# A change to a kernel

A Trainium2 kernel in raw Bass. Each change is traced through the code before it is run; then its result is given, and at the end why.

## The inputs

The reference program's inputs, by name, type and shape:

~~~text
x: float32 [8, 384, 32, 32]
L0_conv_ln_w: float32 [384]
L0_conv_ln_b: float32 [384]
L0_conv_in_proj_w: float32 [1536, 384]
L0_conv_conv_w: float32 [768, 3]
L0_conv_conv_b: float32 [768]
L0_conv_x_proj_w: float32 [56, 768]
L0_conv_dt_proj_w: float32 [768, 24]
L0_conv_dt_proj_b: float32 [768]
L0_conv_A_log: float32 [768, 16]
L0_conv_D: float32 [768]
L0_conv_out_proj_w: float32 [384, 768]
L0_conv_mlp_w1: float32 [1536, 384]
L0_conv_mlp_b1: float32 [1536]
L0_conv_mlp_w2: float32 [384, 1536]
L0_conv_mlp_b2: float32 [384]
L1_conv_gate_w: float32 [384, 4]
L1_conv_gate_b: float32 [4]
L1_conv_w1: float32 [4, 384, 384]
L1_conv_b1: float32 [4, 384]
L1_conv_w2: float32 [4, 384, 384]
L1_conv_b2: float32 [4, 384]
~~~

## The kernel

This version passes the check below. Parts that the changes do not touch are left out, as marked.

~~~python
from contextlib import ExitStack
import numpy as np
import concourse.bass as bass
from concourse import mybir
F32 = mybir.dt.float32
ALU = mybir.AluOpType
ACT = mybir.ActivationFunctionType
AX = mybir.AxisListType
P = 128
NB, C, L = 8, 384, 1024
T = 512
HALVES = L // T
NU = NB * HALVES
DI, NS, RANK = 768, 16, 24
NX = RANK + 2 * NS
HID = 4 * C
E, KTOP = 4, 2
KC, KD, KH = C // P, DI // P, HID // P
CH = T // P
G3 = 3
NG = KD // G3
# ... lines 22 to 27 stand in the diff
        self.b, self.half, self.n = b, half, b * HALVES + half
        self.static = isinstance(b, int)
    def ds(self):
        return bass.ds(self.b, 1)
class Event:
    def __init__(self, sem, per_unit, step=1, primed=False):
        self.sem, self.per_unit, self.step = sem, per_unit, step
# ... lines 35 to 37 left out
    def inc_by(self, instruction):
        instruction.then_inc(self.sem, self.step)
    def wait(self, eng, unit, i=None, back=0):
        i = self.per_unit - 1 if i is None else i
        if unit.static and unit.n < back:
            return
        eng.wait_ge(self.sem, unit.n * (self.per_unit * self.step)
                    + (self.base + (i + 1 - back * self.per_unit) * self.step))
def build(nc, a, out):
    with ExitStack() as ctx:
        def sem(name):
            return ctx.enter_context(nc.semaphore(name))
        x_d = a["x"].rearrange("b (k p) l -> b p k l", p=P)
        out_d = out.rearrange("b (k p) l -> b p k l", p=P)
        x1_t = nc.dram_tensor("x1_scratch", (NB, C, L), F32).ap()
        x1_d = x1_t.rearrange("b (k p) l -> b p k l", p=P)
        b_d = nc.dram_tensor("b_rows", (2, NS, T), F32).ap()
# ... lines 55 to 57 left out
        ident = keep("ident", [P, P])
        st1 = keep("st1", [P, NB, HALVES, KC, 6])
        gn0 = keep("gn0", [P, KC, NB, 2])
        eps = keep("eps", [P, 1])
        psum = [ctx.enter_context(nc.psum_tensor(f"bank{i}", [P, BANK], F32)) for i in range(8)]
# ... lines 63 to 66 left out
        self.sem, self.n, self.at = sem, 0, {}
    def add(self, instruction, mark=None):
# ... lines 69 to 78 left out
        for src, dst, mark in ((mv[:, :, :, 0], mean_ps, "mean"), (tmp, var_ps, "var")):
# ... lines 80 to 99 left out
def layer0(nc, outer, a, sem, psum, ident, st1, gn0, eps, x_d, x1_d, b_d):
    with ExitStack() as ctx:
        def sb(name, shape):
            return ctx.enter_context(nc.sbuf_tensor(name, shape, F32))
        w_in = sb("w_in", [P, KC, 2 * DI])
        w_xp = sb("w_xp", [P, KD, NX])
        w_dt = sb("w_dt", [P, DI])
        w_out = sb("w_out", [P, KD, C])
        conv_w = sb("conv_w", [P, KD, 3])
        conv_b = sb("conv_b", [P, KD])
        dt_b = sb("dt_b", [P, KD])
# ... lines 111 to 114 left out
        b_in = sb("b_in", [P, 2 * KD])
        b1 = sb("b1", [P, KH])
        b2 = sb("b2", [P, KC])
        mean_w = sb("mean_w", [P, P])
        wring = sb("wring", [P, 3, 768])
# ... lines 120 to 135 stand in the diff
        vv = sb("vv", [P, 2, G3, T])
        hh = sb("hh", [P, 2, G3, T])
        hl = sb("hl", [P, NS, KD])
        yy = sb("yy", [P, CH, DI])
        group = vv[:, :, :, :].rearrange("p a g t -> p (a g t)")[:, 0:KC * C].rearrange(
            "p (k c) -> p k c", k=KC)
        st0 = da[:, 0, 0, 0:KC * NB * HALVES * 6].rearrange(
# ... lines 143 to 149 stand in the diff
        s_small, s_group, s_big = sem("small"), sem("group"), sem("big")
        s_xs = [sem(f"stat_x{i}") for i in range(4)]
        s_in = sem("w_in_loaded")
        dv = Chain(sem("b1_dve"))
        s_bact, s_bpe = sem("b1_act"), sem("b1_pe")
        with nc.Block() as block:
            @block.vector
            def _(eng):
# ... lines 158 to 219 left out
        def ev(name, per_unit, step=1, primed=False):
            return Event(sem(name), per_unit, step, primed)
        e_bb = [ev(f"b_row{i}", NS // 4, 16) for i in range(4)]
        e_da, e_v, e_scan = ev("dA", SLOTS), ev("v", SLOTS), ev("scanned", SLOTS)
        e_ht, e_mac, e_hl = ev("hT", SLOTS * CH), ev("mac", SLOTS * CH), ev("h_last", SLOTS)
        e_yt, e_yz = ev("yT", KD), ev("y_skip", KD)
        e_zp, e_sz, e_gt = ev("z_proj", KD), ev("silu_z", KD), ev("gated", KD)
# ... lines 227 to 233 stand in the diff
        e_gn, e_mu, e_ce = ev("gn_applied", KC), ev("ln_mean", 1), ev("centred", KC)
        e_sq, e_var, e_rs = ev("squares", KC), ev("ln_var", 1), ev("ln_rstd", 2)
        e_xh = ev("xhat", KC)
        e_xm, e_xe, e_hi = ev("xm_proj", KD), ev("xm_copied", KD), ev("halo_in", 2)
        e_cv, e_hs, e_xc = ev("conv", 3 * KD), ev("halo_saved", 2), ev("xc", KD)
        e_xp, e_db, e_bw = ev("x_proj", 1), ev("dbc", 1), ev("b_stored", 1, 16)
# ... lines 240 to 279 stand in the diff
            n = k // NG
            if n == 0:
                e_bw.wait(eng, u)
            if n >= 4:
                e_v.wait(eng, u, NG * (n - 4) + NG - 1)
            else:
                e_v.wait(eng, u, NG * (n + NS - 4) + NG - 1, back=1)
            e_bb[n % 4].inc_by(eng.dma_start(
                bb[:, n % 4, :], b_d[u.half, n:n + 1, :].to_broadcast([P, T])))
        def scan_pool(eng, u, k):
            n, g = k // NG, k % NG
            if n == 0:
                e_w.wait(eng, u, G3 * g + G3 - 1)
            if g == 0:
                e_bb[n % 4].wait(eng, u, n // 4)
            if k >= 2:
                e_scan.wait(eng, u, k - 2)
# ... lines 297 to 303 stand in the diff
            if n == 0:
                e_dt.wait(eng, u, G3 * g + G3 - 1)
            if k >= 2:
                e_scan.wait(eng, u, k - 2)
            else:
# ... lines 309 to 315 stand in the diff
            n, g = k // NG, k % NG
            e_da.wait(eng, u, k)
            e_v.wait(eng, u, k)
            if k >= 2:
                e_ht.wait(eng, u, CH * (k - 2) + CH - 1)
                e_hl.wait(eng, u, k - 2)
            else:
                e_ht.wait(eng, u, CH * (SLOTS - 2 + k) + CH - 1, back=1)
                e_hl.wait(eng, u, SLOTS - 2 + k, back=1)
            for i in range(G3):
                j = G3 * g + i
                start = hl[:, n, j:j + 1] if u.half else 0.0
                ins = eng.tensor_tensor_scan(hh[:, k % 2, i, :], da[:, k % 2, i, :],
# ... lines 329 to 351 left out
        def scan_pe(eng, u, k):
            e_scan.wait(eng, u, k)
            for c in range(CH):
                if k >= 1:
                    e_mac.wait(eng, u, CH * (k - 1) + c)
                else:
                    e_mac.wait(eng, u, CH * (SLOTS - 1) + c, back=1)
                for i in range(G3):
                    ins = eng.transpose(ht[c][:, i * P:(i + 1) * P],
# ... lines 361 to 407 stand in the diff
                        e_zp.wait(eng, u, q)
                        e_sz.inc_by(eng.activation(hr[:, q % 3, :], bank("Z", q)[:, :], ACT.Silu,
                                                   bias=b_in[:, KD + q:KD + q + 1]))
                def dve(eng):
                    for q in range(j - 2, j + 1):
                        e_sz.wait(eng, u, q)
# ... lines 414 to 716 stand in the diff
                            for q in range(0, 2 * NG, NG):
                                scan_sync(eng, scan, q)
                        if k + 2 * NG < SLOTS and k % NG == 0:
                            scan_sync(eng, scan, k + 2 * NG)
                    if name == "pool":
                        scan_pool(eng, scan, k)
                    if name == "act":
                        scan_act(eng, scan, k)
                    if name == "dve":
# ... lines 726 to 742 stand in the diff
            with eng.Fori(0, NB - 1) as i:
                step(eng, name, scan=Unit(i, 1), posts=Unit(i, 0), pres=Unit(i + 1, 0))
                step(eng, name, scan=Unit(i + 1, 0), posts=Unit(i, 1), pres=Unit(i + 1, 1))
            step(eng, name, scan=Unit(NB - 1, 1), posts=Unit(NB - 1, 0))
            step(eng, name, posts=Unit(NB - 1, 1))
        with nc.Block() as block:
            @block.sync
            def _(eng):
# ... lines 751 to 753 left out
                e_st.wait(eng, Unit(NB - 1, 1))
# ... lines 755 to 766 left out
def layer1(nc, outer, a, sem, psum, ident, st1, eps, x1_d, w_d, out_d):
    with ExitStack() as ctx:
        def sb(name, shape):
            return ctx.enter_context(nc.sbuf_tensor(name, shape, F32))
        w1 = sb("w1e", [P, E, KC, C])
        w2 = sb("w2e", [P, E, KC, C])
        b1 = sb("b1e", [P, E, KC])
# ... lines 774 to 801 left out
        pres = sb("pres", [P, KTOP, E])
# ... lines 803 to 976 left out
        def ev(name, per_unit, step=1):
            return Event(sem(name), per_unit, step)
# ... lines 979 to 988 left out
        def wait_image(event, eng, b, back=0):
# ... lines 990 to 1131 left out
    w_m1 = l0("mlp_w1").reshape(KH // 2, 2, P, KC, P).transpose(0, 4, 1, 3, 2)
    w_m2 = l0("mlp_w2").reshape(KC, P, 2, KH // 2, P).transpose(0, 2, 4, 3, 1)
# ... lines 1134 to 1168 left out
~~~

## The check

Each version is built for the chip and then run in the instruction-level simulator with its race detector on. The run must end, and the outputs must be finite and agree with the reference within bounds. A version can fail by a data race, a semaphore race, a deadlock, NaN or inf, wrong values, a read of memory that it has not written, or a refusal by the build. The simulator fills memory that was never written with NaN and refuses most reads of bytes that still belong to an earlier tile.

## Change 1, to the kernel above

~~~diff
--- before.py
+++ after.py
@@ -22,6 +22,8 @@
 SLOTS = NS * NG
 GN_EPS, LN_EPS = 1e-5, 1e-5
 GN_CH = C // 32
+HH = KH // 2
+DENSE_SLOTS = SLOTS - 1
 BANK = 512
 class Unit:
     def __init__(self, b, half):
@@ -120,16 +122,14 @@
         xn = sb("xn", [P, 2, KC, T])
         xc = sb("xc", [P, 2, KD, T])
         hr = sb("hr", [P, 3, T])
-        tt = sb("tt", [P, KC, T])
         xr = sb("xr", [P, KC, T])
         xm = sb("xm", [P, 3, T + 2])
+        tt = xm[:, :, 0:T]
         halo = sb("halo", [P, KD, 2])
         rstd = sb("rstd", [P, T])
         dbc = sb("dbc", [P, T])
-        spa = sb("spa", [P, 2, T])
-        spb = sb("spb", [P, 2, T])
-        dt = sb("dt", [P, KD, T])
-        wu = sb("wu", [P, KD, T])
+        dt = sb("dt", [P, 2, KD, T])
+        wu = sb("wu", [P, 2, KD, T])
         ct = sb("ct", [P, 2, CH, NS])
         bb = sb("bb", [P, 4, T])
         da = sb("da", [P, 2, G3, T])
@@ -143,7 +143,7 @@
             "p (k b h s) -> p k b h s", k=KC, b=NB, h=HALVES)
         mv0 = da[:, 1, 0, 0:KC * NB * 2].rearrange("p (k b s) -> p k b s", k=KC, b=NB)
         tmp0 = da[:, 1, 1, 0:KC * NB].rearrange("p (k b) -> p k b", k=KC)
-        xs = [xn[:, 0, :, :], xn[:, 1, :, :], tt[:, :, :], xr[:, :, :]]
+        xs = [xn[:, 0, :, :], xn[:, 1, :, :], hr[:, :, :], xr[:, :, :]]
         small = [(conv_w, "conv_w"), (conv_b, "conv_b"), (dt_b, "dt_b"), (d_sk, "D"),
                  (a_neg, "A_log"), (ln_w, "ln_w"), (ln_b, "ln_b"), (b1, "mlp_b1"),
                  (b2, "mlp_b2")]
@@ -227,7 +227,7 @@
         e_op, e_t = ev("out_proj", KC), ev("t_copied", KC)
         e_m1, e_ge, e_m2 = (
             ev("mlp1", KH, primed=True), ev("gelu", KH), ev("mlp2", 2 * KC, primed=True))
-        e_x1, e_bn = ev("x1", KC), ev("x1_stats", KC, primed=True)
+        e_x1, e_bn = ev("x1", 2 * KC), ev("x1_stats", KC, primed=True)
         e_xr, e_st = ev("xr_loaded", 1, 16), ev("x1_stored", 1, 16, primed=True)
         e_ws = [ev(f"mlp_w{i}", 4, 16) for i in range(3)]
         e_xin = ev("x_loaded", 1, 16)
@@ -240,40 +240,41 @@
         e_ct, e_cc = ev("C_T", 1), ev("C_copied", 1)
         e_dp, e_sp = ev("dt_proj", KD), ev("softplus", 4 * KD)
         e_dt, e_w = ev("dt", KD), ev("dt_x", KD)
-        post_list = ([("Y", j, (e_yz, j)) for j in range(KD)]
-                     + [("Z", j, (e_sz, j)) for j in range(KD)]
-                     + [("O", m, (e_t, m)) for m in range(KC)]
-                     + [("M1", m, (e_ge, m)) for m in range(KH)]
-                     + [("M2", m, (e_x1, m)) for m in range(KC)])
-        pre_list = ([("MU", 0, (e_ce, KC - 1)), ("VAR", 0, (e_rs, 0))]
-                    + [("XM", j, (e_xe, j)) for j in range(KD)]
-                    + [("XP", 0, (e_db, 0)), ("CT", 0, (e_cc, 0))]
-                    + [("DT", j, (e_sp, 4 * j + 1)) for j in range(KD)])
-        post_pos = {(s[0], s[1]): i for i, s in enumerate(post_list)}
-        pre_pos = {(s[0], s[1]): i for i, s in enumerate(pre_list)}
+        order = ([("post", "Y", j, (e_yz, j)) for j in range(KD)]
+                 + [("post", "Z", j, (e_sz, j)) for j in range(KD)]
+                 + [("post", "O", m, (e_t, m)) for m in range(KC)]
+                 + [("post", "M1", m, (e_ge, m)) for m in (0, 1)]
+                 + [("pre", "MU", 0, (e_ce, KC - 1))]
+                 + [("post", "M1", m, (e_ge, m)) for m in (2, 3)]
+                 + [("pre", "VAR", 0, (e_rs, 0))]
+                 + [("post", "M1", m, (e_ge, m)) for m in (4, 5)]
+                 + [("post", "M2", m, (e_x1, m)) for m in range(KC)]
+                 + [("post", "M1", m, (e_ge, m)) for m in range(HH, KH)]
+                 + [("post", "M2", m, (e_x1, m)) for m in range(KC, 2 * KC)]
+                 + [("pre", "XM", j, (e_xe, j)) for j in range(KD)]
+                 + [("pre", "XP", 0, (e_db, 0)), ("pre", "CT", 0, (e_cc, 0))]
+                 + [("pre", "DT", j, (e_sp, 4 * j + 1)) for j in range(KD)])
         NDB = 4
-        dense = psum[4:8]
-        ht = psum[0:4]
+        place = {(s[1], s[2]): i for i, s in enumerate(order)}
+        dense, ht = psum[4:8], psum[0:4]
         def bank(name, i):
-            pos = post_pos.get((name, i), pre_pos.get((name, i)))
-            return dense[pos % NDB]
-        def bank_free(eng, unit, name, i):
-            if (name, i) in post_pos:
-                pos, own, other, back = post_pos[(name, i)], post_list, pre_list, -1
-                if unit.static and unit.n >= NU - 1:
-                    other, back = post_list, 1
+            return dense[place[(name, i)] % NDB]
+        def bank_free(eng, units, name, i):
+            pos = place[(name, i)]
+            same = [s for q, s in enumerate(order[:pos]) if q % NDB == pos % NDB and s[0] in units]
+            if same:
+                kind, _, _, (event, at) = same[-1]
+                event.wait(eng, units[kind], at)
+                return
+            if "pre" in units:
+                kind, unit, back = "pre", units["pre"], 1
+            elif units["post"].n + 1 < NU:
+                kind, unit, back = "pre", units["post"], -1
             else:
-                pos, own, other, back = pre_pos[(name, i)], pre_list, post_list, 2
-                if unit.static and unit.n < 2:
-                    other, back = pre_list, 1
-            if pos >= NDB:
-                event, at = own[pos - NDB][2]
-                event.wait(eng, unit, at)
-                return
-            before = [s for q, s in enumerate(other) if q % NDB == pos % NDB]
-            event, at = before[-1][2]
+                kind, unit, back = "post", units["post"], 1
+            same = [s for q, s in enumerate(order) if q % NDB == pos % NDB and s[0] == kind]
+            event, at = same[-1][3]
             event.wait(eng, unit, at, back=back)
-        scan_w = {}
         def scan_sync(eng, u, k):
             if k % NG:
                 return
@@ -297,7 +298,7 @@
             else:
                 e_scan.wait(eng, u, SLOTS - 2 + k, back=1)
             e_v.inc_by(eng.tensor_tensor(
-                vv[:, k % 2, :, :], wu[:, G3 * g:G3 * g + G3, :],
+                vv[:, k % 2, :, :], wu[:, u.half, G3 * g:G3 * g + G3, :],
                 bb[:, n % 4:n % 4 + 1, :].to_broadcast([P, G3, T]), ALU.mult))
         def scan_act(eng, u, k):
             n, g = k // NG, k % NG
@@ -309,7 +310,7 @@
                 e_scan.wait(eng, u, SLOTS - 2 + k, back=1)
             for i in range(G3):
                 j = G3 * g + i
-                ins = eng.activation(da[:, k % 2, i, :], dt[:, j, :], ACT.Exp,
+                ins = eng.activation(da[:, k % 2, i, :], dt[:, u.half, j, :], ACT.Exp,
                                      scale=a_neg[:, j, n:n + 1])
             e_da.inc_by(ins)
         def scan_dve(eng, u, k):
@@ -361,47 +362,51 @@
                                         hh[:, k % 2, i, c * P:(c + 1) * P], ident[:, :])
                 e_ht.inc_by(ins)
         def hid(u, m):
-            if m < KD:
-                return xc[:, u.half, m, :]
-            if m < KD + KC:
-                return xn[:, u.half, m - KD, :]
-            return hr[:, m - KD - KC, :]
+            return hr[:, m - HH, :] if HH <= m < HH + 3 else xc[:, u.half, m % 9, :]
         def stream(q):
-            return a["w_m1"][q] if q < KH // 2 else a["w_m2"][q - KH // 2]
+            h, r = q // 6, q % 6
+            return a["w_m1"][3 * h + r] if r < 3 else a["w_m2"][2 * (r - 3) + h]
         def stream_sync(eng, u, q):
+            h, r = (q - 3) // 6, (q - 3) % 6
             if q < 3:
-                e_m2.wait(eng, u, 2 * KC - 3 + q, back=1)
-            elif q < KH // 2 + 3:
-                e_m1.wait(eng, u, 2 * (q - 3) + 1)
+                e_m2.wait(eng, u, KC + q, back=1)
+            elif r < 3:
+                e_m1.wait(eng, u, HH * h + 2 * r + 1)
             else:
-                e_m2.wait(eng, u, q - 3 - KH // 2)
+                e_m2.wait(eng, u, KC * h + r - 3)
             e_ws[q % 3].inc_by(eng.dma_start(wring[:, q % 3, :], stream(q)))
-        def post(u):
-            st = []
+        def stages_of(units):
+            st = {}
+            u, v = units.get("post"), units.get("pre")
             def y_stage(j):
                 def pe(eng):
                     if j == 0:
                         e_mac.wait(eng, u)
-                    bank_free(eng, u, "Y", j)
+                    bank_free(eng, units, "Y", j)
                     for c in range(CH):
                         ins = eng.transpose(bank("Y", j)[:, c * P:(c + 1) * P],
                                             yy[:, c, j * P:(j + 1) * P], ident[:, :])
                     e_yt.inc_by(ins)
+                    yield 0.5
                 def dve(eng):
                     e_yt.wait(eng, u, j)
                     e_yz.inc_by(eng.scalar_tensor_tensor(
                         out=xc[:, u.half, j, :], in0=xc[:, u.half, j, :],
                         scalar=d_sk[:, j:j + 1], in1=bank("Y", j)[:, :],
                         op0=ALU.mult, op1=ALU.add))
-                return (0.5, {"pe": pe, "dve": dve})
+                st[("Y", j)] = (0.5, {"pe": (0, pe), "dve": (1, dve)})
             def z_stage(j):
                 def pe(eng):
-                    bank_free(eng, u, "Z", j)
+                    bank_free(eng, units, "Z", j)
                     for k in range(KC):
                         ins = eng.matmul(bank("Z", j)[:, :], w_in[:, k, DI + j * P:DI + (j + 1) * P],
                                          xn[:, u.half, k, :], start=(k == 0), stop=(k == KC - 1))
-                    e_zp.inc_by(ins)
+                        if k == KC - 1:
+                            e_zp.inc_by(ins)
+                        yield 1
                 def act(eng):
+                    if j == 2:
+                        last_pre(eng)
                     for q in range(j - 2, j + 1):
                         if q >= 3:
                             e_gt.wait(eng, u, q - 3)
@@ -414,303 +419,337 @@
                         e_yz.wait(eng, u, q)
                         e_gt.inc_by(eng.tensor_tensor(xc[:, u.half, q, :], xc[:, u.half, q, :],
                                                       hr[:, q % 3, :], ALU.mult))
-                return (3, {"pe": pe} | ({"act": act, "dve": dve} if j % 3 == 2 else {}))
+                st[("Z", j)] = (3, {"pe": (0, pe)}
+                                | ({"act": (1, act), "dve": (1, dve)} if j % 3 == 2 else {}))
+            def last_pre(eng):
+                if not (u.static and u.n >= NU - 1):
+                    e_dt.wait(eng, u, back=-1)
             def o_stage(m):
                 def pe(eng):
-                    bank_free(eng, u, "O", m)
+                    bank_free(eng, units, "O", m)
                     e_gt.wait(eng, u)
                     for k in range(KD):
                         ins = eng.matmul(bank("O", m)[:, :], w_out[:, k, m * P:(m + 1) * P],
                                          xc[:, u.half, k, :], start=(k == 0), stop=(k == KD - 1))
-                    e_op.inc_by(ins)
+                        if k == KD - 1:
+                            e_op.inc_by(ins)
+                        yield 1
                 def act(eng):
                     if m == 0:
                         e_m1.wait(eng, u, back=1)
                     e_op.wait(eng, u, m)
                     e_t.inc_by(eng.activation(tt[:, m, :], bank("O", m)[:, :], ACT.Copy))
-                return (6, {"pe": pe, "act": act})
+                st[("O", m)] = (6, {"pe": (0, pe), "act": (1, act)})
             def m1_stage(m):
+                q = m // 2 + (3 if m >= HH else 0)
                 def pe(eng):
-                    bank_free(eng, u, "M1", m)
+                    bank_free(eng, units, "M1", m)
                     if m == 0:
                         e_t.wait(eng, u)
                     if m % 2 == 0:
-                        e_ws[m // 2 % 3].wait(eng, u, m // 2 // 3)
-                    w = wring[:, m // 2 % 3, :].rearrange("p (m k c) -> p m k c", m=2, k=KC)
+                        e_ws[q % 3].wait(eng, u, q // 3)
+                    w = wring[:, q % 3, :].rearrange("p (m k c) -> p m k c", m=2, k=KC)
                     for k in range(KC):
                         ins = eng.matmul(bank("M1", m)[:, :], w[:, m % 2, k, :], tt[:, k, :],
                                          start=(k == 0), stop=(k == KC - 1))
-                    e_m1.inc_by(ins)
+                        if k == KC - 1:
+                            e_m1.inc_by(ins)
+                        yield 1
                 def act(eng):
-                    for q in range(m - 3, m + 1):
-                        e_m1.wait(eng, u, q)
-                        e_ge.inc_by(eng.activation(hid(u, q), bank("M1", q)[:, :], ACT.Gelu,
-                                                   bias=b1[:, q:q + 1]))
-                return (3, {"pe": pe} | ({"act": act} if m % 4 == 3 else {}))
-            def m2_stage(m):
+                    if m == HH + 2 and v:
+                        e_var.wait(eng, v)
+                    if m == KH - 1:
+                        e_m2.wait(eng, u, KC - 1)
+                    for i in range(m - 2, m + 1):
+                        e_m1.wait(eng, u, i)
+                        e_ge.inc_by(eng.activation(hid(u, i), bank("M1", i)[:, :], ACT.Gelu,
+                                                   bias=b1[:, i:i + 1]))
+                st[("M1", m)] = (3, {"pe": (0, pe)} | ({"act": (1, act)} if m % 3 == 2 else {}))
+            def m2_stage(i):
+                h, m = i // KC, i % KC
+                q = 3 + 6 * h + m
                 def pe(eng):
-                    bank_free(eng, u, "M2", m)
-                    for h in range(2):
-                        q = KH // 2 + 2 * m + h
-                        e_ws[q % 3].wait(eng, u, q // 3)
+                    bank_free(eng, units, "M2", i)
+                    e_ws[q % 3].wait(eng, u, q // 3)
+                    w = wring[:, q % 3, :].rearrange("p (k c) -> p k c", k=HH)
+                    for k in range(HH):
                         if m == 0:
-                            e_ge.wait(eng, u, 6 * h + 5)
-                        w = wring[:, q % 3, :].rearrange("p (k c) -> p k c", k=6)
-                        for k in range(6):
-                            ins = eng.matmul(bank("M2", m)[:, :], w[:, k, :], hid(u, 6 * h + k),
-                                             start=(h + k == 0), stop=(h == 1 and k == 5))
-                        e_m2.inc_by(ins)
+                            e_ge.wait(eng, u, HH * h + k)
+                        ins = eng.matmul(bank("M2", i)[:, :], w[:, k, :], hid(u, HH * h + k),
+                                         start=(k == 0), stop=(k == HH - 1))
+                        if k == HH - 1:
+                            e_m2.inc_by(ins)
+                        yield 1
                 def dve(eng):
-                    if m == 0:
+                    if i == 0:
                         e_xr.wait(eng, u)
-                    e_m2.wait(eng, u, 2 * m + 1)
-                    e_x1.inc_by(eng.scalar_tensor_tensor(
-                        out=xr[:, m, :], in0=bank("M2", m)[:, :], scalar=b2[:, m:m + 1],
-                        in1=xr[:, m, :], op0=ALU.add, op1=ALU.add))
+                    e_m2.wait(eng, u, i)
+                    if h == 0:
+                        e_x1.inc_by(eng.scalar_tensor_tensor(
+                            out=xr[:, m, :], in0=bank("M2", i)[:, :], scalar=b2[:, m:m + 1],
+                            in1=xr[:, m, :], op0=ALU.add, op1=ALU.add))
+                        return
                     e_x1.wait(eng, u, m)
+                    e_x1.inc_by(eng.tensor_tensor(xr[:, m, :], xr[:, m, :], bank("M2", i)[:, :],
+                                                  ALU.add))
+                    e_x1.wait(eng, u, i)
                     e_bn.inc_by(eng.bn_stats(
                         st1[:, u.ds(), u.half, m, :].rearrange("p o s -> p (o s)"), xr[:, m, :]))
-                return (12, {"pe": pe, "dve": dve})
-            def dma_stage(q):
+                st[("M2", i)] = (HH, {"pe": (0, pe), "dve": (1, dve)})
+            def load_x():
                 def sync(eng):
-                    stream_sync(eng, u, q)
-                return (0, {"sync": sync})
-            def load_xr():
+                    e_zp.wait(eng, v, back=2)
+                    e_xin.inc_by(eng.dma_start(xn[:, v.half, :, :], x_half(x_d, v)))
+                def dve(eng):
+                    e_xin.wait(eng, v)
+                    for k in range(KC):
+                        s = [gn0[:, k, v.ds(), i] for i in range(2)]
+                        e_gn.inc_by(eng.tensor_scalar(
+                            xn[:, v.half, k, :], xn[:, v.half, k, :], s[0], s[1],
+                            ALU.subtract, ALU.mult))
+                return sync, dve
+            def mu_stage():
+                def pe(eng):
+                    bank_free(eng, units, "MU", 0)
+                    e_gn.wait(eng, v)
+                    for k in range(KC):
+                        ins = eng.matmul(bank("MU", 0)[:, :], mean_w[:, :], xn[:, v.half, k, :],
+                                         start=(k == 0), stop=(k == KC - 1))
+                    e_mu.inc_by(ins)
+                    yield 3
+                def dve(eng):
+                    e_mu.wait(eng, v)
+                    for k in range(KC):
+                        e_ce.inc_by(eng.tensor_tensor(xn[:, v.half, k, :], xn[:, v.half, k, :],
+                                                      bank("MU", 0)[:, :], ALU.subtract))
+                def act(eng):
+                    e_gt.wait(eng, v, back=2)
+                    for k in range(KC):
+                        e_ce.wait(eng, v, k)
+                        e_sq.inc_by(eng.activation(hr[:, k, :], xn[:, v.half, k, :], ACT.Square))
+                st[("MU", 0)] = (3, {"pe": (0, pe), "dve": (1, dve), "act": (1, act)})
+            def var_stage():
+                def pe(eng):
+                    bank_free(eng, units, "VAR", 0)
+                    for k in range(KC):
+                        e_sq.wait(eng, v, k)
+                        ins = eng.matmul(bank("VAR", 0)[:, :], mean_w[:, :], hr[:, k, :],
+                                         start=(k == 0), stop=(k == KC - 1))
+                    e_var.inc_by(ins)
+                    yield 3
+                def act(eng):
+                    e_xh.wait(eng, v, back=1)
+                    e_var.wait(eng, v)
+                    e_rs.inc_by(eng.activation(rstd[:, :], bank("VAR", 0)[:, :], ACT.Ln,
+                                               bias=eps[:, 0:1]))
+                    e_rs.wait(eng, v, 0)
+                    e_rs.inc_by(eng.activation(rstd[:, :], rstd[:, :], ACT.Exp, scale=-0.5))
+                def dve(eng):
+                    e_rs.wait(eng, v)
+                    for k in range(KC):
+                        e_xh.inc_by(eng.tensor_tensor(xn[:, v.half, k, :], xn[:, v.half, k, :],
+                                                      rstd[:, :], ALU.mult))
+                st[("VAR", 0)] = (3, {"pe": (0, pe), "act": (1, act), "dve": (2, dve)})
+            def xm_stage(j):
+                q = j // 3
+                def pe(eng):
+                    bank_free(eng, units, "XM", j)
+                    e_xh.wait(eng, v)
+                    for k in range(KC):
+                        ins = eng.matmul(bank("XM", j)[:, :], w_in[:, k, j * P:(j + 1) * P],
+                                         xn[:, v.half, k, :], start=(k == 0), stop=(k == KC - 1))
+                        if k == KC - 1:
+                            e_xm.inc_by(ins)
+                        yield 1
+                def act(eng):
+                    if q:
+                        e_hs.wait(eng, v, 0)
+                        e_cv.wait(eng, v, 8)
+                    elif j == 0:
+                        e_hs.wait(eng, v, back=1)
+                        e_cv.wait(eng, v, back=1)
+                        e_dt.wait(eng, v, back=1)
+                        e_m1.wait(eng, v, back=2)
+                    e_xm.wait(eng, v, j)
+                    e_xe.inc_by(eng.activation(xm[:, j % 3, 2:T + 2], bank("XM", j)[:, :],
+                                               ACT.Identity, bias=b_in[:, j:j + 1]))
+                def dve(eng):
+                    edge = xm[:, :, 0:2]
+                    if q:
+                        e_cv.wait(eng, v, 8)
+                    else:
+                        e_cv.wait(eng, v, back=1)
+                        e_m1.wait(eng, v, back=2)
+                    if v.half:
+                        e_hs.wait(eng, v, q, back=1)
+                        ins = eng.tensor_copy(edge, halo[:, 3 * q:3 * q + 3, :])
+                    else:
+                        ins = eng.memset(edge, 0.0)
+                    e_hi.inc_by(ins)
+                    e_xe.wait(eng, v, j)
+                    e_hi.wait(eng, v, q)
+                    e_hs.inc_by(eng.tensor_copy(halo[:, 3 * q:3 * q + 3, :], xm[:, :, T:T + 2]))
+                    if q:
+                        e_xc.wait(eng, v, 2)
+                    else:
+                        e_m2.wait(eng, v, back=2)
+                    for tap in range(3):
+                        for i in range(3 * q, 3 * q + 3):
+                            src = xm[:, i % 3, 2 - tap:T + 2 - tap]
+                            w = conv_w[:, i, 2 - tap:3 - tap]
+                            if tap == 0:
+                                ins = eng.tensor_scalar(hr[:, i % 3, :], src, w, None, ALU.mult)
+                            else:
+                                e_cv.wait(eng, v, 9 * q + 3 * (tap - 1) + i % 3)
+                                ins = eng.scalar_tensor_tensor(
+                                    out=hr[:, i % 3, :], in0=src, scalar=w, in1=hr[:, i % 3, :],
+                                    op0=ALU.mult, op1=ALU.add)
+                            e_cv.inc_by(ins)
+                def silu(eng):
+                    if q == 0:
+                        e_m2.wait(eng, v, back=2)
+                    for i in range(3 * q, 3 * q + 3):
+                        e_cv.wait(eng, v, 9 * q + 6 + i % 3)
+                        e_xc.inc_by(eng.activation(xc[:, v.half, i, :], hr[:, i % 3, :], ACT.Silu,
+                                                   bias=conv_b[:, i:i + 1]))
+                st[("XM", j)] = (3, {"pe": (0, pe), "act": (1, act)}
+                                 | ({"dve": (1, dve), "act2": (2, silu)} if j % 3 == 2 else {}))
+            def xp_stage():
+                def pe(eng):
+                    bank_free(eng, units, "XP", 0)
+                    for k in range(KD):
+                        e_xc.wait(eng, v, k)
+                        ins = eng.matmul(bank("XP", 0)[0:NX, :], w_xp[:, k, :],
+                                         xc[:, v.half, k, :], start=(k == 0), stop=(k == KD - 1))
+                        if k == KD - 1:
+                            e_xp.inc_by(ins)
+                        yield 1
+                def act(eng):
+                    e_bw.wait(eng, v, back=1)
+                    e_dp.wait(eng, v, back=1)
+                    e_ct.wait(eng, v, back=1)
+                    e_xp.wait(eng, v)
+                    e_db.inc_by(eng.activation(dbc[0:NX, :], bank("XP", 0)[0:NX, :], ACT.Copy))
                 def sync(eng):
-                    e_st.wait(eng, u, back=1)
-                    e_bn.wait(eng, u, back=1)
-                    e_xr.inc_by(eng.dma_start(xr[:, :, :], x_half(x_d, u)))
-                return (0, {"sync": sync})
-            def store_x1():
-                def sync(eng):
-                    e_x1.wait(eng, u)
-                    e_st.inc_by(eng.dma_start(x_half(x1_d, u), xr[:, :, :]))
-                return (0, {"sync": sync})
-            st.append(load_xr())
-            st += [y_stage(j) for j in range(KD)]
-            st += [dma_stage(q) for q in range(3)]
-            st += [z_stage(j) for j in range(KD)]
-            st += [o_stage(m) for m in range(KC)]
-            for m in range(KH):
-                st.append(m1_stage(m))
-                if m % 2:
-                    st.append(dma_stage(m // 2 + 3))
-            for m in range(KC):
-                st.append(m2_stage(m))
-                if m == 0:
-                    st += [dma_stage(9), dma_stage(10)]
-                if m == 1:
-                    st += [dma_stage(11)]
-            st.append(store_x1())
-            return st
+                    e_db.wait(eng, v)
+                    e_bw.inc_by(eng.dma_start(b_d[v.half, :, :], dbc[RANK:RANK + NS, :]))
+                st[("XP", 0)] = (6, {"pe": (0, pe), "act": (0, act), "sync": (1, sync)})
+            def ct_stage():
+                def pe(eng):
+                    e_db.wait(eng, v)
+                    bank_free(eng, units, "CT", 0)
+                    for c in range(CH):
+                        ins = eng.transpose(bank("CT", 0)[:, c * P:(c + 1) * P],
+                                            dbc[:, c * P:(c + 1) * P], ident[:, :])
+                    e_ct.inc_by(ins)
+                    yield 0.5
+                def dve(eng):
+                    e_ct.wait(eng, v)
+                    c_t = bank("CT", 0)[:, :].rearrange("p (c r) -> p c r", c=CH)
+                    e_cc.inc_by(eng.tensor_copy(ct[:, v.half, :, :], c_t[:, :, RANK + NS:NX]))
+                st[("CT", 0)] = (0.5, {"pe": (0, pe), "dve": (0, dve)})
+            def dt_stage(j):
+                def pe(eng):
+                    bank_free(eng, units, "DT", j)
+                    e_dp.inc_by(eng.matmul(bank("DT", j)[:, :], w_dt[:, j * P:(j + 1) * P],
+                                           dbc[:, :], start=True, stop=True))
+                    yield 1
+                sa, sb_ = tt[:, j % 3, :], hr[:, j % 3, :]
+                def act(eng):
+                    if j >= 3:
+                        e_dt.wait(eng, v, j - 3)
+                    e_dp.wait(eng, v, j)
+                    ps = bank("DT", j)[:, :]
+                    e_sp.inc_by(eng.activation(sb_, ps, ACT.Abs, bias=dt_b[:, j:j + 1]))
+                    e_sp.inc_by(eng.activation(sa, ps, ACT.Identity, bias=dt_b[:, j:j + 1]))
+                    e_sp.wait(eng, v, 4 * j)
+                    e_sp.inc_by(eng.activation(sb_, sb_, ACT.Exp, scale=-1.0))
+                    e_sp.wait(eng, v, 4 * j + 2)
+                    e_sp.inc_by(eng.activation(sb_, sb_, ACT.Ln, bias=1.0))
+                def dve(eng):
+                    if j == 0:
+                        e_da.wait(eng, v, back=2)
+                        e_v.wait(eng, v, back=2)
+                    e_sp.wait(eng, v, 4 * j + 3)
+                    e_dt.inc_by(eng.scalar_tensor_tensor(
+                        out=dt[:, v.half, j, :], in0=sa, scalar=0.0, in1=sb_,
+                        op0=ALU.max, op1=ALU.add))
+                    e_dt.wait(eng, v, j)
+                    e_w.inc_by(eng.tensor_tensor(wu[:, v.half, j, :], dt[:, v.half, j, :],
+                                                 xc[:, v.half, j, :], ALU.mult))
+                st[("DT", j)] = (1, {"pe": (0, pe), "act": (0, act), "dve": (0, dve)})
+            def load_xr(eng):
+                e_st.wait(eng, u, back=1)
+                e_bn.wait(eng, u, back=1)
+                e_xr.inc_by(eng.dma_start(xr[:, :, :], x_half(x_d, u)))
+            def store_x1(eng):
+                e_x1.wait(eng, u)
+                e_st.inc_by(eng.dma_start(x_half(x1_d, u), xr[:, :, :]))
+            loads = {}
+            if u:
+                for j in range(KD):
+                    y_stage(j)
+                    z_stage(j)
+                for m in range(KC):
+                    o_stage(m)
+                for m in range(KH):
+                    m1_stage(m)
+                for i in range(2 * KC):
+                    m2_stage(i)
+                loads[("Y", 0)] = [load_xr] + [lambda eng, q=q: stream_sync(eng, u, q)
+                                               for q in range(3)]
+                for q in range(3, 12):
+                    h, r = (q - 3) // 6, (q - 3) % 6
+                    at = ("M1", HH * h + 2 * r + 1) if r < 3 else ("M2", KC * h + r - 3)
+                    loads[at] = [lambda eng, q=q: stream_sync(eng, u, q)]
+                loads[("M2", 2 * KC - 1)] = [store_x1]
+            if v:
+                sync, gn = load_x()
+                mu_stage()
+                var_stage()
+                for j in range(KD):
+                    xm_stage(j)
+                xp_stage()
+                ct_stage()
+                for j in range(KD):
+                    dt_stage(j)
+                before = ("O", 0) if u else ("MU", 0)
+                loads.setdefault(before, []).append(sync)
+                st[before][1]["dve0"] = (0 if u else -1, gn)
+            return st, loads
         def x_half(d, u):
             s = slice(u.half * T, (u.half + 1) * T)
             if u.static:
                 return d[u.b, :, :, s]
             return d[u.ds(), :, :, s].rearrange("o p k l -> (o p) k l")
-        def pre_front(u):
-            st = []
-            def load():
-                def sync(eng):
-                    e_m2.wait(eng, u, back=2)
-                    e_xin.inc_by(eng.dma_start(xn[:, u.half, :, :], x_half(x_d, u)))
-                def dve(eng):
-                    e_xin.wait(eng, u)
-                    for k in range(KC):
-                        s = [gn0[:, k, u.ds(), i] for i in range(2)]
-                        e_gn.inc_by(eng.tensor_scalar(
-                            xn[:, u.half, k, :], xn[:, u.half, k, :], s[0], s[1],
-                            ALU.subtract, ALU.mult))
-                return (0, {"sync": sync, "dve": dve})
-            def mu_stage():
-                def pe(eng):
-                    bank_free(eng, u, "MU", 0)
-                    e_gn.wait(eng, u)
-                    for k in range(KC):
-                        ins = eng.matmul(bank("MU", 0)[:, :], mean_w[:, :], xn[:, u.half, k, :],
-                                         start=(k == 0), stop=(k == KC - 1))
-                    e_mu.inc_by(ins)
-                def dve(eng):
-                    e_mu.wait(eng, u)
-                    for k in range(KC):
-                        e_ce.inc_by(eng.tensor_tensor(xn[:, u.half, k, :], xn[:, u.half, k, :],
-                                                      bank("MU", 0)[:, :], ALU.subtract))
-                def act(eng):
-                    for k in range(KC):
-                        e_ce.wait(eng, u, k)
-                        e_sq.inc_by(eng.activation(hr[:, k, :], xn[:, u.half, k, :], ACT.Square))
-                return (3, {"pe": pe, "dve": dve, "act": act})
-            def var_stage():
-                def pe(eng):
-                    bank_free(eng, u, "VAR", 0)
-                    for k in range(KC):
-                        e_sq.wait(eng, u, k)
-                        ins = eng.matmul(bank("VAR", 0)[:, :], mean_w[:, :], hr[:, k, :],
-                                         start=(k == 0), stop=(k == KC - 1))
-                    e_var.inc_by(ins)
-                def act(eng):
-                    e_xh.wait(eng, u, back=1)
-                    e_var.wait(eng, u)
-                    e_rs.inc_by(eng.activation(rstd[:, :], bank("VAR", 0)[:, :], ACT.Ln,
-                                               bias=eps[:, 0:1]))
-                    e_rs.wait(eng, u, 0)
-                    e_rs.inc_by(eng.activation(rstd[:, :], rstd[:, :], ACT.Exp, scale=-0.5))
-                def dve(eng):
-                    e_rs.wait(eng, u)
-                    for k in range(KC):
-                        e_xh.inc_by(eng.tensor_tensor(xn[:, u.half, k, :], xn[:, u.half, k, :],
-                                                      rstd[:, :], ALU.mult))
-                return (3, {"pe": pe, "act": act, "dve": dve})
-            def xm_stage(j):
-                q = j // 3
-                def pe(eng):
-                    bank_free(eng, u, "XM", j)
-                    e_xh.wait(eng, u)
-                    for k in range(KC):
-                        ins = eng.matmul(bank("XM", j)[:, :], w_in[:, k, j * P:(j + 1) * P],
-                                         xn[:, u.half, k, :], start=(k == 0), stop=(k == KC - 1))
-                    e_xm.inc_by(ins)
-                def act(eng):
-                    if q:
-                        e_hs.wait(eng, u, 0)
-                        e_cv.wait(eng, u, 8)
-                    else:
-                        e_hs.wait(eng, u, back=1)
-                        e_cv.wait(eng, u, back=1)
-                    e_xm.wait(eng, u, j)
-                    e_xe.inc_by(eng.activation(xm[:, j % 3, 2:T + 2], bank("XM", j)[:, :],
-                                               ACT.Identity, bias=b_in[:, j:j + 1]))
-                def dve(eng):
-                    edge = xm[:, :, 0:2]
-                    js = range(3 * q, 3 * q + 3)
-                    if q:
-                        e_cv.wait(eng, u, 8)
-                    else:
-                        e_cv.wait(eng, u, back=1)
-                    if u.half:
-                        e_hs.wait(eng, u, q, back=1)
-                        ins = eng.tensor_copy(edge, halo[:, 3 * q:3 * q + 3, :])
-                    else:
-                        ins = eng.memset(edge, 0.0)
-                    e_hi.inc_by(ins)
-                    e_xe.wait(eng, u, j)
-                    e_hi.wait(eng, u, q)
-                    e_hs.inc_by(eng.tensor_copy(halo[:, 3 * q:3 * q + 3, :], xm[:, :, T:T + 2]))
-                    if q:
-                        e_xc.wait(eng, u, 2)
-                    for tap in range(3):
-                        for i in js:
-                            src = xm[:, i % 3, 2 - tap:T + 2 - tap]
-                            w = conv_w[:, i, 2 - tap:3 - tap]
-                            if tap == 0:
-                                ins = eng.tensor_scalar(hr[:, i % 3, :], src, w, None, ALU.mult)
-                            else:
-                                e_cv.wait(eng, u, 9 * q + 3 * (tap - 1) + i % 3)
-                                ins = eng.scalar_tensor_tensor(
-                                    out=hr[:, i % 3, :], in0=src, scalar=w, in1=hr[:, i % 3, :],
-                                    op0=ALU.mult, op1=ALU.add)
-                            e_cv.inc_by(ins)
-                def act_silu(eng):
-                    for i in range(3 * q, 3 * q + 3):
-                        e_cv.wait(eng, u, 9 * q + 6 + i % 3)
-                        e_xc.inc_by(eng.activation(xc[:, u.half, i, :], hr[:, i % 3, :], ACT.Silu,
-                                                   bias=conv_b[:, i:i + 1]))
-                return (3, {"pe": pe, "act": act}
-                        | ({"dve": dve, "act2": act_silu} if j % 3 == 2 else {}))
-            st.append(load())
-            st.append((0, {"gap": 1}))
-            st.append(mu_stage())
-            st.append((0, {"gap": 2}))
-            st.append(var_stage())
-            st.append((0, {"gap": 2}))
-            st += [xm_stage(j) for j in range(KD)]
-            return st
-        def pre_back(u):
-            def pe(eng):
-                bank_free(eng, u, "XP", 0)
-                for k in range(KD):
-                    e_xc.wait(eng, u, k)
-                    ins = eng.matmul(bank("XP", 0)[0:NX, :], w_xp[:, k, :], xc[:, u.half, k, :],
-                                     start=(k == 0), stop=(k == KD - 1))
-                e_xp.inc_by(ins)
-                e_db.wait(eng, u)
-                for j in range(KD):
-                    if j == 1:
-                        bank_free(eng, u, "CT", 0)
-                        for c in range(CH):
-                            ins = eng.transpose(bank("CT", 0)[:, c * P:(c + 1) * P],
-                                                dbc[:, c * P:(c + 1) * P], ident[:, :])
-                        e_ct.inc_by(ins)
-                    bank_free(eng, u, "DT", j)
-                    e_dp.inc_by(eng.matmul(bank("DT", j)[:, :], w_dt[:, j * P:(j + 1) * P],
-                                           dbc[:, :], start=True, stop=True))
-            def act(eng):
-                e_bw.wait(eng, u, back=1)
-                e_dp.wait(eng, u, back=1)
-                e_ct.wait(eng, u, back=1)
-                e_xp.wait(eng, u)
-                e_db.inc_by(eng.activation(dbc[0:NX, :], bank("XP", 0)[0:NX, :], ACT.Copy))
-                for j in range(KD):
-                    if j >= 2:
-                        e_dt.wait(eng, u, j - 2)
-                    else:
-                        e_dt.wait(eng, u, KD - 2 + j, back=1)
-                    e_dp.wait(eng, u, j)
-                    ps, sa, sb_ = bank("DT", j)[:, :], spa[:, j % 2, :], spb[:, j % 2, :]
-                    e_sp.inc_by(eng.activation(sb_, ps, ACT.Abs, bias=dt_b[:, j:j + 1]))
-                    e_sp.inc_by(eng.activation(sa, ps, ACT.Identity, bias=dt_b[:, j:j + 1]))
-                    e_sp.wait(eng, u, 4 * j)
-                    e_sp.inc_by(eng.activation(sb_, sb_, ACT.Exp, scale=-1.0))
-                    e_sp.wait(eng, u, 4 * j + 2)
-                    e_sp.inc_by(eng.activation(sb_, sb_, ACT.Ln, bias=1.0))
-            def dve(eng):
-                e_da.wait(eng, u, back=1)
-                e_v.wait(eng, u, back=1)
-                for j in range(KD):
-                    e_sp.wait(eng, u, 4 * j + 3)
-                    e_dt.inc_by(eng.scalar_tensor_tensor(
-                        out=dt[:, j, :], in0=spa[:, j % 2, :], scalar=0.0, in1=spb[:, j % 2, :],
-                        op0=ALU.max, op1=ALU.add))
-                    if j >= 1:
-                        times_x(eng, j - 1)
-                    if j == 2:
-                        e_ct.wait(eng, u)
-                        c_t = bank("CT", 0)[:, :].rearrange("p (c r) -> p c r", c=CH)
-                        e_cc.inc_by(eng.tensor_copy(ct[:, u.half, :, :], c_t[:, :, RANK + NS:NX]))
-                times_x(eng, KD - 1)
-            def times_x(eng, j):
-                e_dt.wait(eng, u, j)
-                e_w.inc_by(eng.tensor_tensor(wu[:, j, :], dt[:, j, :], xc[:, u.half, j, :],
-                                             ALU.mult))
-            def sync(eng):
-                e_db.wait(eng, u)
-                e_bw.inc_by(eng.dma_start(b_d[u.half, :, :], dbc[RANK:RANK + NS, :]))
-            return {"pe": pe, "act": act, "dve": dve, "sync": sync}
-        def plan(stages):
-            gaps = sum(s[1]["gap"] for s in stages if "gap" in s[1])
-            total = sum(s[0] for s in stages)
-            per = total / max(SLOTS - 3 - gaps, 1)
-            at = {e: [[] for _ in range(SLOTS + 4)] for e in ("pe", "act", "dve", "sync")}
-            done, extra = 0.0, 0
-            for work, parts in stages:
-                if "gap" in parts:
-                    extra += parts["gap"]
+        def step(eng, name, scan=None, posts=None, pres=None):
+            units = {k: x for k, x in (("post", posts), ("pre", pres)) if x}
+            st, loads = stages_of(units)
+            total = sum(s[0] for s in st.values())
+            per = total / DENSE_SLOTS
+            end = SLOTS + 6
+            at = [[] for _ in range(end)]
+            pe_parts, done = [], 0.0
+            for _, sname, i, _ in order:
+                if (sname, i) not in st:
                     continue
-                slot = int(done / per) + extra
+                work, parts = st[(sname, i)]
                 done += work
-                for e, f in parts.items():
-                    if e == "pe" or e == "sync":
-                        at[e][slot].append(f)
-                    elif e == "act2":
-                        at["act"][slot + 2].append(f)
-                    else:
-                        at[e][slot + 1].append(f)
-            return at
-        def step(eng, name, scan=None, posts=None, pres=None):
-            stages = (post(posts) if posts else []) + (pre_front(pres) if pres else [])
-            at = plan(stages)[name] if name != "pool" else None
-            tables = name == "act"
-            for k in range(SLOTS + 4):
+                slot = min(int((done - 1e-6) / per), SLOTS - 1)
+                if name == "pe":
+                    pe_parts.append(parts["pe"][1])
+                for e, (lag, f) in parts.items():
+                    if e.rstrip("02") == name and e != "pe":
+                        at[max(slot + lag, 0)].append(f)
+                if name == "sync":
+                    for f in loads.get((sname, i), []):
+                        at[slot].append(f)
+            if name == "pe":
+                def run():
+                    for f in pe_parts:
+                        yield from f(eng)
+                work_left, spent = run(), 0.0
+            for k in range(end):
                 if scan and k < SLOTS:
                     if name == "sync":
                         if k == 0:
@@ -726,17 +765,20 @@
                         scan_dve(eng, scan, k)
                     if name == "pe":
                         scan_pe(eng, scan, k)
-                if at:
-                    for f in at[k]:
-                        f(eng)
+                for f in at[k]:
+                    f(eng)
+                if name == "pe":
+                    while spent < (k + 1) * per or k == end - 1:
+                        w = next(work_left, None)
+                        if w is None:
+                            break
+                        spent += w
                 if scan and name == "dve" and k < SLOTS:
                     if k >= 1:
                         mac_dve(eng, scan, k - 1)
                     last_dve(eng, scan, k)
                     if k == SLOTS - 1:
                         mac_dve(eng, scan, k)
-            if pres and name != "pool":
-                pre_back(pres)[name](eng)
         def program(eng, name):
             step(eng, name, pres=Unit(0, 0))
             step(eng, name, scan=Unit(0, 0), pres=Unit(0, 1))
~~~

### Trace

1. The hunks in order.
- Constants: `HH = KH // 2` = 6, `DENSE_SLOTS = SLOTS - 1`.
- Buffers: `tt` becomes the view `xm[:, :, 0:T]`; `spa` and `spb` go; `dt` and `wu` gain a half dimension.
- Prologue: `xs[2]` is `hr`.
- `e_x1` counts 6 per unit.
- Banks: one `order` list of posts and pres; `bank_free` takes `units`.
- Scan: `wu` and `dt` are indexed by `u.half`.
- `hid`, `stream`, `stream_sync`: new hidden-tile and weight order.
- Stages: `stages_of(units)` replaces `post`, `pre_front` and `pre_back`; PE parts are generators; each other part has a lag.
- `step`: a new slot table; PE work is paced by `spent`; the separate `pre_back` call at the end goes.

2. Space. Removed: tt 6144 + spa 4096 + spb 4096 = 14336 B per partition. Added: 12288 for dt and 12288 for wu. Net +10240. The sum in bytes:
- w_in 18432, w_xp 1344, w_dt 3072, w_out 9216, mean_w 512, wring 9216: 41792.
- xn 12288, xc 24576, hr 6144, xr 6144, xm 6168, halo 48, rstd 2048, dbc 2048: 59464, giving 101256.
- dt and wu 49152, ct 512, bb 8192, da, vv and hh 36864, hl 384, yy 12288: 107392, giving 208648.
- ident 512, st1 1152, gn0 192, eps 4, and the small vectors about 660: about 211170.

The Trainium skill's SBUF page gives about 208 KiB = 212992 B usable. The sum fits by about 1.8 KB, if the left-out lines 111 to 114 hold only the small vectors that `small` names.

3. Bank positions. Y 0-5, Z 6-11, O 12-14, M1 0,1 at 15,16, MU 17, M1 2,3 at 18,19, VAR 20, M1 4,5 at 21,22, M2 0-2 at 23-25, M1 6-11 at 26-31, M2 3-5 at 32-34, XM 35-40, XP 41, CT 42, DT 43-48. Does each reuse wait for the last reader? M1 4 is in bank 1, after MU, and waits `(e_ce, KC - 1)`. M2 1 is in bank 0, after VAR, and waits `(e_rs, 0)`. M1 7 is in bank 3 and waits e_x1 index 0. Y0 has no earlier entry and waits for the previous unit's last pre in its bank, DT1 (44 % 4 = 0). In the posts-only last step the branch takes posts with back=1. These reuse waits name readers.

4. Shared buffers. `tt` now overlaps `xm`. Could O write it while DT of the next unit still reads it? `last_pre` at Z2 makes ACT wait `e_dt.wait(eng, u, back=-1)` first. Could XM overwrite `tt` under M1? XM0's act has `e_m1.wait(eng, v, back=2)`, and v.n - 2 is the post's unit. DVE's edge write has the same wait. For DT, ACT passes `e_xp` only after every xc, so after the conv reads of xm and the silu reads of hr. The halo copy reads columns T to T+1, outside the `tt` view. `wu[half]` is rewritten after `e_v.wait(eng, v, back=2)`, `dt[half]` after e_da with back=2.

5. hr. M1 6-8 write hr after `e_var.wait(eng, v)`, so after the VAR matmul read the squares. MU's squares wait e_gt of v-2. `hid(9..11)` uses xc tiles 0-2, and M1 11 waits `e_m2.wait(eng, u, KC - 1)`; the hidden tiles 0-2 are read by then.

6. Slot table, pre-only step (the first two steps). Works: MU 3, VAR 3, XM 18, XP 6, CT 0.5, DT 6 = 36.5. `per` = 36.5 / 31 = 1.177, since NG = 6 // 3 = 2 and SLOTS = 32.
- XM5: done = 24, slot 20; act at 21, dve at 21, silu ("act2", lag 2) at 22.
- XP: done = 30, slot 25, act lag 0 at 25.

ACT emits the silu before the XP copy. These steps are in order.

7. Slot table, combined step (first loop body: posts Unit(i,0), pres Unit(i+1,0)). Post work: Y 3 + Z 18 + O 18 + M1 36 + M2 36 = 111. With pre: 147.5. `per` = 147.5 / 31 = 4.758. Running `done`: Z5 21, O2 39, M1 1 45, MU 48, M1 3 54, VAR 57, M1 5 63, M2 2 81, M1 11 99, M2 5 117, then:
- XM2: 126, slot 26; act 27, dve 27, silu 28.
- XM3: 129, slot 27; act 28. It is appended after XM2's silu in the same list.
- XM5: 135, 135/4.758 = 28.37, slot 28; act 29, dve 29, silu 30.
- XP: 141, 141/4.758 = 29.63, slot 29; act lag 0, so 29.

The question is whether ACT reaches XM5's silu before the XP copy. The list for slot 29 is run whole before slot 30: `for f in at[k]: f(eng)`. It holds XM5's act and then XP's act (DT0's follows). The silu for i = 3, 4, 5 is in `at[30]`.

8. Follow it. XP's act runs `e_xp.wait(eng, v)` on ACT. `e_xp` is incremented only by the last XP matmul. Before it, PE executes `e_xc.wait(eng, v, k)` for k = 0 to 5. For v.n = 2 at i = 0, k = 3 needs 12 + 4 = 16 (plus the base of an unprimed event). XM2's silu has brought it to 15. The next increments come only from `silu` of q = 1, `e_xc.inc_by(eng.activation(xc[:, v.half, i, :], ...))`, which is behind the wait on ACT. ACT waits for PE and PE waits for ACT. The Trainium skill's PSUM page calls the ScalarE queue strict FIFO, and a wait in that engine's instruction stream is not passed by the later silu. DVE, sync or Pool never increment `e_xc` or `e_xp`, so nothing breaks the cycle.

9. Recheck of the arithmetic that decides this. The slot is computed after `done += work`, so the stage's own work counts. XP's work is 6 and it moves one slot only, from 28 to 29; silu's lag of 2 gives 30. For a correct order, XP would have to be in slot 30 or later, from 142.74 up; it stands at 141. The `min(..., SLOTS - 1)` clamp at 31 does not matter. M2's work is HH = 6 and its six stages give 36, so the total holds.

10. The other early-lag places. CT's dve has lag 0 at slot 29, in the same list as XM5's dve but after it; it waits e_ct, which follows XP. VAR's dve at 13 comes before M2 0's at 15. The first M1 act group, at slot 11, follows MU's act in the list; MU's squares wait on DVE's centring at slot 11 and on PE's MU, neither of which waits on those gelus. No second cycle appears.

11. Weighing. Space is close but sums below the limit. The bank and buffer sharing traced above has waits. The ACT order in the first combined step is fixed at emission and independent of timing: XP's copy stands before the silu that it transitively needs. The forecast is a deadlock in the first pass of the loop, after the two pre-only steps run through.

Verdict before the run: it deadlocks (chance of passing: 4 in 100).

### Result

The version deadlocked.

~~~text
DeadlockException: Deadlock detected!
simulate(): machine quiescent with 44 timeline(s) still parked — deadlock:
  core 0 I-1492: parked on SemWait { wait: SyncWait { sync_type: semaphore, id: 157, ant_name: Some("dt_proj"), wait_mode: sem_ge_imm, wait_value: Some(7), wait_reg: None }, receive_overhead_ns: 8 }
  core 0 I-3311: parked on SemWait { wait: SyncWait { sync_type: semaphore, id: 155, ant_name: Some("C_T"), wait_mode: sem_ge_imm, wait_value: Some(2), wait_reg: None }, receive_overhead_ns: 7 }
[cut]
~~~

## Trying a fix

`C_T` at 2 and `dt_proj` at 7 are DVE's CT wait and ACT's DT0 wait for unit 1, in the second step, so before the loop that step 8 blames. There `per` is 36.5 / 31 = 1.177. CT has `done` 30.5, slot 25, and DVE lag 0. PE issues CT in slot 25 too, after `scan_pe` 25, which waits for `mac` of slot 24. DVE emits `mac_dve(24)` only after `at[25]`, where it waits for `C_T`. PE cannot reach CT or DT0. The new zero lags set this off. DT5 (PE and DVE in slot 30) repeats the slip, and in the loop XP's zero ACT lag puts its copy before XM5's `silu`, as step 8 found. A repair must place every consumer of PE work at least one slot later.

~~~diff
--- before.py
+++ after.py
@@ -634,5 +634,5 @@
                     e_db.wait(eng, v)
                     e_bw.inc_by(eng.dma_start(b_d[v.half, :, :], dbc[RANK:RANK + NS, :]))
-                st[("XP", 0)] = (6, {"pe": (0, pe), "act": (0, act), "sync": (1, sync)})
+                st[("XP", 0)] = (6, {"pe": (0, pe), "act": (1, act), "sync": (1, sync)})
             def ct_stage():
                 def pe(eng):
@@ -648,5 +648,5 @@
                     c_t = bank("CT", 0)[:, :].rearrange("p (c r) -> p c r", c=CH)
                     e_cc.inc_by(eng.tensor_copy(ct[:, v.half, :, :], c_t[:, :, RANK + NS:NX]))
-                st[("CT", 0)] = (0.5, {"pe": (0, pe), "dve": (0, dve)})
+                st[("CT", 0)] = (0.5, {"pe": (0, pe), "dve": (1, dve)})
             def dt_stage(j):
                 def pe(eng):
@@ -678,5 +678,5 @@
                     e_w.inc_by(eng.tensor_tensor(wu[:, v.half, j, :], dt[:, v.half, j, :],
                                                  xc[:, v.half, j, :], ALU.mult))
-                st[("DT", j)] = (1, {"pe": (0, pe), "act": (0, act), "dve": (0, dve)})
+                st[("DT", j)] = (1, {"pe": (0, pe), "act": (1, act), "dve": (1, dve)})
             def load_xr(eng):
                 e_st.wait(eng, u, back=1)
~~~

In the second step CT's DVE part moves to slot 26, after `mac_dve(24)`, and DT5 to slot 31. In the loop XP's copy joins slot 30 behind XM5's `silu`, whose stage comes earlier in `order`; DT1 to DT5 end in slot 31, inside `end`. No space or count changes. The tightest other wait, XM0 in slot 5 on `xhat` from DVE slot 7, holds. A race or a left-out wait that the deadlock hid is the remaining risk. Chance of passing: 80 in 100.

The patched version passed the check.

The run confirms that the three lag edits clear the deadlock and that no race or wrong value was hidden behind it; the patched version was not run on a chip. They cure the fault by emitting those parts one slot later. No run tested the XP edit alone. "A repair must place every consumer of PE work at least one slot later" is too wide: `mac_dve` stands behind DVE's `at[k]`, not ACT's, so an ACT part with lag 0 does not by itself close that cycle.

## Why change 1 failed

The rule comes from the emission order in `step`: a DVE part in slot k must not wait for PE work issued after `scan_pe` of slot k, because that call needs the MAC of slot k - 1, which DVE emits behind `at[k]`. The kernel before the change ran `pre_back` after the whole slot loop, behind every MAC.

The second rule is for ACT's lists: XP's copy, and the DT parts behind it, must follow the last `silu`, which XP's matmuls need.

A chip would hang too: the waits form a cycle, and the Trainium skill's hang page names unsatisfiable semaphore waits as a cause.

The trace in hindsight. The forecast of a deadlock came true by another cause: steps 7 to 9 decided it with a cycle in the loop's first combined step, which the failing run did not reach. That cycle is real by the code. The patched version removes it with lag 1 for the ACT parts of XP and DT.

Step 6, "These steps are in order", and step 11, "after the two pre-only steps run through", are false: the second step also scans and stops at slot 25.

Step 10, "No second cycle appears", is false: in slot 29 CT's DVE wait precedes the MAC of slot 28, which `scan_pe` of slot 29 needs before PE issues CT.

Step 3, "DT1 (44 % 4 = 0)", names the wrong stage: the last pre in that bank is DT5, position 48.

Step 2 rested on left-out lines; the result shows that the kernel built.

To carry over. When dense stages are re-slotted among scan slots, write out each engine's order within one slot. In every step that scans, check that no DVE part waits, directly or through ACT, on PE work issued behind a scan part of PE that needs a MAC emitted later on DVE; a wait on PE work issued before that scan part is safe in this respect. In every step, check also that no ACT part waits, through PE, on work emitted later on ACT.
